# A change to a kernel

A Trainium2 kernel in Tile for eight cores. Each change is traced through the code before it is run; then its result is given, and at the end why.

## The inputs

From the reference program:

~~~python
kernel_name = 'mk_adj_preln_d2_adj_r2_d24bcc'
_drawn_inputs = setup_float32
def setup_float32(seed: int=0):
    np.random.seed(seed)
    _w = jnp.asarray
    def _rec_inputs():
        import jax
        import jax.numpy as jnp
        _gk = jax.random.key(0)
        x = -0.000929 + 1 * jax.random.normal(jax.random.fold_in(_gk, 1), (8192, 64), jnp.float32)
        _a = jax.random.bernoulli(jax.random.fold_in(_gk, 2), 0.000976562, (8192, 8192))
        _a = jnp.logical_or(_a, jnp.eye(8192, dtype=bool))
        _af = _a.astype(jnp.float32)
        _af = _af * jax.random.uniform(jax.random.fold_in(_gk, 3), (8192, 8192), jnp.float32, 0.05, 1)
        adj = _af
        return (x, adj)
    x, adj = _rec_inputs()
    def _L0_gnn_setup():
        import jax, jax.numpy as jnp
        import numpy as np
        P_DROP = 0.1
        key = jax.random.key(0)
        k1, k2, k3 = jax.random.split(key, 3)
        N, D = (8192, 64)
        x = jax.random.normal(k1, (N, D), dtype=jnp.float32)
        adj = jax.random.uniform(k2, (N, N), dtype=jnp.float32)
        u = jax.random.uniform(k3, (N, D), dtype=jnp.float32)
        return {'x': x, 'adj': adj, 'u': u}
    _L0_gnn_all = _L0_gnn_setup()
    _L0_gnn_in = {k: v for k, v in _L0_gnn_all.items() if k in ('u',)}
    del _L0_gnn_all
    def _L1_gnn_setup():
        import jax, jax.numpy as jnp
        import numpy as np
        HOP = 2
        N = 8192
        HIDDEN = 64
        key = jax.random.key(0)
        k1, k2, k3 = jax.random.split(key, 3)
        user_embs = jax.random.normal(k1, (N, HIDDEN), dtype=jnp.float32)
        adj = jax.random.uniform(k2, (N, N), dtype=jnp.float32)
        limit = float(np.sqrt(6.0 / (2 * HIDDEN + HIDDEN)))
        W = jax.random.uniform(k3, (HOP, 2 * HIDDEN, HIDDEN), dtype=jnp.float32, minval=-limit, maxval=limit)
        return {'user_embs': user_embs, 'adj': adj, 'W': W}
    _L1_gnn_all = _L1_gnn_setup()
    _L1_gnn_in = {k: v for k, v in _L1_gnn_all.items() if k in ('W',)}
    del _L1_gnn_all
    return {'x': x, 'adj': adj, 'L0_gnn_u': _L0_gnn_in['u'], 'L1_gnn_W': _L1_gnn_in['W']}
def setup_float32(seed=0):
    import zlib
    import numpy as np
    out = dict(_drawn_inputs(seed))
    spreads = {}
    factors = {}
    for name, (base, spread) in spreads.items():
        noise = np.random.default_rng([zlib.crc32(name.encode()), seed]).standard_normal(out[name].shape)
        drawn = base * np.exp(spread * noise) if base else spread * noise
        out[name] = jnp.asarray(drawn.astype(out[name].dtype))
    for name, factor in factors.items():
        out[name] = (out[name] * factor).astype(out[name].dtype)
    return out
def setup_inputs():
    return {k: jnp.asarray(v).astype(jnp.bfloat16) for k, v in setup_float32(0).items()}
~~~

## The kernel

This version passes the check below.

~~~python
import concourse.bass as bass
from concourse import mybir
from concourse.masks import make_identity
BF = mybir.dt.bfloat16
F32 = mybir.dt.float32
ALU = mybir.AluOpType
ACTF = mybir.ActivationFunctionType
AXX = mybir.AxisListType.X
EPS = 1e-05
NB = 8
def colbase(v):
    return 512 * (v % 2) + 128 * (v // 2)
def input_shard_spec():
    rows = (("core_a", "core_b", "hbm"), None)
    return {"x": rows, "adj": rows, "L0_gnn_u": rows}
def kernel(tc, ins, outs):
    nc = tc.nc
    x, adj, u, W = ins["x"], ins["adj"], ins["L0_gnn_u"], ins["L1_gnn_W"]
    out = outs[0]
    groups = [list(range(8))]
    adj_v = adj.rearrange("(g x v) (c a j) -> v g a x c j", v=NB, x=32, a=4, c=8)
    adj_c = adj.rearrange("(g x v) (c a j) -> v c a x g j", v=NB, x=32, a=4, c=8)
    with (
        tc.sbuf_pool(name="sb", bufs=1) as sb,
        tc.sbuf_pool(name="ld", bufs=5) as ld,
        tc.sbuf_pool(name="wk", bufs=2) as wk,
        tc.psum_pool(name="ps", bufs=1) as ps,
    ):
        xin = sb.tile([128, NB, 64], BF, name="xin")
        uin = sb.tile([128, NB, 64], BF, name="uin")
        eps = sb.tile([128, 1], F32, name="eps")
        mhalf = sb.tile([128, 1], F32, name="mhalf")
        warm = sb.tile([128, 1], F32, name="warm")
        wall = sb.tile([128, 4, 128], BF, name="wall")
        w1s = sb.tile([128, 64], BF, name="w1s")
        w1a, w1b, w2a, w2b = (wall[:, k, :] for k in range(4))
        ident = sb.tile([128, 128], BF, name="ident")
        aT = sb.tile([128, 32, 1024], F32, name="aT")
        aTb = aT[:].bitcast(BF).rearrange("p w (i q) -> p w i q", q=2)
        h0mine = sb.tile([128, NB, 64], BF, name="h0mine")
        h1mine = sb.tile([128, NB, 64], BF, name="h1mine")
        g2mine = sb.tile([128, NB, 64], BF, name="g2mine")
        fin = sb.tile([128, NB, 64], BF, name="fin")
        x1 = sb.tile([128, NB, 64], F32, name="x1")
        th = sb.tile([128, NB, 64], F32, name="th")
        h0 = sb.tile([128, 8, NB, 64], BF, name="h0")
        h1 = [sb.tile([128, 8, 64], BF, name=f"h1_{v}") for v in range(NB)]
        g2 = [sb.tile([128, 8, 2, 64], BF, name=f"g2_{k}") for k in range(4)]
        res = [sb.tile([128, 8, 4, 64], BF, name=f"res_{k}") for k in range(2)]
        h1T = sb.tile([128, 4, 128], BF, name="h1T")
        h2T = sb.tile([128, 4, 128], BF, name="h2T")
        shared = [h0[:]] + [t[:] for t in h1] + [t[:] for t in g2] + [t[:] for t in res]
        with tc.collective(replica_groups=groups, shared_outs=shared, sems=16) as cc, tc.manual_schedule():
            def gather(k, dst, src, acquire):
                inc = cc.remote_dma_broadcast_einops(dst, src, remote_sem=cc.sems[k], repeat="R p f -> S p R f")
                if acquire is not None:
                    cc.wait_inc(cc.sems[k], owed.pop(k, 0) + inc, acquire=[acquire])
                else:
                    owed[k] = owed.get(k, 0) + inc
            owed = {}
            def rows(v, g, nc_):
                t = ld.tile([128, 2048], BF, name="t")
                for a in range(4):
                    nc.sync.dma_start(
                        out=t[32 * a:32 * a + 32, :256 * nc_].rearrange("p (c j) -> p c j", c=nc_), in_=adj_v[v, g, a][:, :nc_]
                    )
                c0 = colbase(v) + 32 * g
                nc.vector.transpose(
                    out=aT[:, :4 * nc_, c0:c0 + 32].rearrange("p (c b) i -> p c b i", b=4),
                    in_=t[:, :256 * nc_].bitcast(F32).rearrange("p (c y b) -> p c b y", c=nc_, b=4),
                )
            def cols(v, c, t, eng, parts):
                for a in parts:
                    eng.dma_start(out=t[32 * a:32 * a + 32], in_=adj_c[v, c, a])
            def cols_early(v):
                us = [ld.tile([128, 4, 256], BF, name="u", bufs=2) for _ in range(2)]
                cols(v, 6, us[0], nc.gpsimd, range(4))
                cols(v, 7, us[1], nc.gpsimd, range(2))
                return us
            def flip(t, v, c):
                nc.vector.transpose(
                    out=aT[:, 4 * c:4 * c + 4, colbase(v):colbase(v) + 128].rearrange("p b (g x) -> p g b x", x=32),
                    in_=t[:].bitcast(F32).rearrange("p g (y b) -> p g b y", b=4),
                )
            nc.sync.dma_start(out=xin[:], in_=x.rearrange("(p v) d -> p v d", v=NB))
            nc.sync.dma_start(out=uin[:], in_=u.rearrange("(p v) d -> p v d", v=NB))
            nc.vector.memset(eps[:], EPS)
            nc.vector.memset(wall[:], 0.0)
            nc.vector.memset(mhalf[:], -0.5)
            nc.scalar.activation(out=warm[:], in_=eps[:], func=ACTF.Sqrt)
            s1 = sb.tile([128, NB], F32, name="s1")
            s2 = sb.tile([128, NB], F32, name="s2")
            xc, sq = x1, th
            keep = sb.tile([128, NB, 64], F32, name="keep")
            nc.vector.tensor_reduce(out=s1[:], in_=xin[:], axis=AXX, op=ALU.add)
            nc.vector.tensor_scalar(out=s1[:], in0=s1[:], scalar1=1.0 / 64, scalar2=None, op0=ALU.mult)
            nc.vector.tensor_tensor(out=xc[:], in0=xin[:], in1=s1[:].unsqueeze(2).broadcast_to([128, NB, 64]), op=ALU.subtract)
            nc.scalar.activation(out=sq[:], in_=xc[:], func=ACTF.Square)
            nc.vector.tensor_scalar(out=keep[:], in0=uin[:], scalar1=0.1, scalar2=1.0 / (1.0 - 0.1), op0=ALU.is_ge, op1=ALU.mult)
            nc.vector.tensor_reduce(out=s2[:], in_=sq[:], axis=AXX, op=ALU.add)
            nc.scalar.activation(out=s2[:], in_=s2[:], func=ACTF.Sqrt, bias=eps[:], scale=1.0 / 64)
            nc.vector.scalar_tensor_tensor(out=keep[:], in0=xc[:], scalar=0.0, in1=keep[:], op0=ALU.max, op1=ALU.mult)
            nc.vector.reciprocal(out=s2[:], in_=s2[:])
            nc.vector.tensor_tensor(out=h0mine[:], in0=keep[:], in1=s2[:].unsqueeze(2).broadcast_to([128, NB, 64]), op=ALU.mult)
            make_identity(nc, ident[:])
            gather(0, h0[:].rearrange("p c v d -> p c (v d)"), h0mine[:].rearrange("p v d -> p (v d)"), h0[:])
            agg = [[ps.tile([128, 256], F32, name=f"agg{k}{h}") for h in range(2)] for k in range(2)]
            agg_open = set()
            done = set()
            def hop1(vis, vj, last=False):
                for k in range(2):
                    for h in range(2):
                        vv = sorted(v // 2 for v in vis if v % 2 == k and v // 4 == h)
                        if not vv:
                            continue
                        lo, hi = vv[0], vv[-1] + 1
                        assert hi - lo == len(vv)
                        for c in range(8):
                            col = c % 2
                            nc.tensor.matmul(
                                agg[k][h][64 * col:64 * col + 64, 128 * (lo - 2 * h):128 * (hi - 2 * h)],
                                h1[vj][:, c, :], aTb[:, 4 * c + vj // 2, 512 * k + 128 * lo:512 * k + 128 * hi, vj % 2],
                                start=(k, h, col) not in agg_open, stop=last and c >= 6,
                                tile_position=(0, 64 * col), skip_group_check=True,
                            )
                            agg_open.add((k, h, col))
                for vi in vis:
                    assert (vi, vj) not in done
                    done.add((vi, vj))
            def hop1g(v, vj, g0, g1, cs=range(8)):
                k, h = v % 2, v // 4
                r0, r1 = colbase(v) + 32 * g0, colbase(v) + 32 * g1
                off = 512 * k + 256 * h
                for c in cs:
                    col = c % 2
                    nc.tensor.matmul(
                        agg[k][h][64 * col:64 * col + 64, r0 - off:r1 - off], h1[vj][:, c, :], aTb[:, 4 * c + vj // 2, r0:r1, vj % 2],
                        start=False, stop=False, tile_position=(0, 64 * col), skip_group_check=True,
                    )
            aggS = [[sb.tile([128, 256], BF, name=f"aggS{k}{h}") for h in range(2)] for k in range(2)]
            def close(h):
                nc.vector.tensor_copy(out=aggS[0][h][:], in_=agg[0][h][:])
                nc.scalar.copy(out=aggS[1][h][:], in_=agg[1][h][:])
            ys = {}
            def keep_warm(n):
                d = ps.tile([128, 512], F32, name="gp")
                for _ in range(n):
                    nc.tensor.matmul(d[:], ident[:], h0[:, 0, :, :].rearrange("p s d -> p (s d)"), start=True, stop=True)
            def hop0(v, c):
                if c == 0:
                    ys[v] = ps.tile([128, 64], F32, name="y", bufs=2)
                    nc.tensor.matmul(ys[v][:], ident[:], xin[:, v, :], start=True, stop=False)
                for s in range(NB):
                    nc.tensor.matmul(
                        ys[v][:], aTb[:, 4 * c + s // 2, colbase(v):colbase(v) + 128, s % 2], h0[:, c, s, :],
                        start=False, stop=(c == 7 and s == 7),
                    )
            def norm(v):
                y = ys[v]
                st = wk.tile([128, 6], F32, name="st")
                mv = wk.tile([128, 2], F32, name="mv")
                sd = wk.tile([128, 1], F32, name="sd")
                z = wk.tile([128, 64], F32, name="z")
                nc.vector.bn_stats(out=st[:], in_=y[:])
                nc.vector.bn_aggr(out=mv[:], in_=st[:])
                nc.vector.tensor_scalar(out=z[:], in0=y[:], scalar1=mv[:, 0:1], scalar2=0.0, op0=ALU.subtract, op1=ALU.max)
                nc.gpsimd.tensor_scalar(out=sd[:], in0=mv[:, 1:2], scalar1=EPS, scalar2=None, op0=ALU.add)
                nc.gpsimd.tensor_tensor(out=sd[:], in0=sd[:], in1=mhalf[:], op=ALU.pow)
                nc.gpsimd.tensor_tensor(out=h1mine[:, v, :], in0=z[:], in1=sd[:].broadcast_to([128, 64]), op=ALU.mult)
                gather(1 + v, h1[v][:], h1mine[:, v, :], h1[v][:])
                nc.scalar.copy(out=x1[:, v, :], in_=y[:])
            nl = {}
            def norm_last(v, part):
                y = ys[v]
                if part == 0:
                    st = wk.tile([128, 6], F32, name="st")
                    mv = wk.tile([128, 2], F32, name="mv")
                    sd = wk.tile([128, 1], F32, name="sd")
                    nc.vector.bn_stats(out=st[:], in_=y[:])
                    nc.vector.bn_aggr(out=mv[:], in_=st[:])
                    nc.scalar.activation(out=sd[:], in_=mv[:, 1:2], func=ACTF.Sqrt, bias=eps[:])
                    nl[v] = mv, sd
                else:
                    mv, sd = nl[v]
                    z = wk.tile([128, 64], F32, name="z")
                    nc.vector.tensor_scalar(out=z[:], in0=y[:], scalar1=mv[:, 0:1], scalar2=0.0, op0=ALU.subtract, op1=ALU.max)
                    nc.vector.reciprocal(out=sd[:], in_=sd[:])
                    nc.vector.tensor_scalar(out=h1mine[:, v, :], in0=z[:], scalar1=sd[:], scalar2=None, op0=ALU.mult)
                    gather(1 + v, h1[v][:], h1mine[:, v, :], h1[v][:])
                    nc.scalar.copy(out=x1[:, v, :], in_=y[:])
            def halves(out, lhsT, rhs, **kw):
                for k in range(2):
                    m = slice(64 * k, 64 * k + 64)
                    nc.tensor.matmul(out[m], lhsT[:, m], rhs, tile_position=(0, 64 * k), skip_group_check=True, **kw)
            def full(out, lhsT, rhs, **kw):
                nc.tensor.matmul(out, lhsT, rhs, skip_group_check=True, **kw)
            def flip_h1(vv, eng):
                tp = ps.tile([128, 128], F32, name="y", bufs=2)
                halves(tp[:], h1mine[:, 2 * vv:2 * vv + 2, :].rearrange("p k d -> p (k d)"), ident[:], start=True, stop=True)
                eng(out=h1T[:, vv, :], in_=tp[:])
            def full(out, lhsT, rhs, **kw):
                nc.tensor.matmul(out, lhsT, rhs, skip_group_check=True, **kw)
            def flip_h1(vv, eng):
                tp = ps.tile([128, 128], BF, name="y", bufs=2)
                nc.tensor.transpose(tp[:], h1mine[:, 2 * vv:2 * vv + 2, :].rearrange("p k d -> p (k d)"), ident[:])
                eng(out=h1T[:, vv, :], in_=tp[:])
            for v in range(NB):
                split = v > 5
                if v == 7:
                    us = cols_early(7)
                for g in range(4):
                    rows(v, g, 6 if split else 8)
                    if v in (1, 2, 3, 4) and g == 1:
                        norm(v - 1)
                    if (v, g) in ((5, 0), (6, 1)):
                        norm_last(v - 1, 0)
                        norm_last(v - 1, 1)
                    if v == 5 and g == 1:
                        us = cols_early(6)
                    if v == 7 and g < 2:
                        norm_last(6, g)
                if v == 4:
                    keep_warm(6)
                if v == 5:
                    hop1([0, 1, 2, 3, 4], 4)
                if v == 6:
                    for vj in range(5):
                        hop1g(6, vj, 0, 2, range(6))
                    hop1([0], 5)
                if split:
                    cols(v, 7, us[1], nc.sync, range(2, 4))
                    flip(us[0], v, 6)
                    flip(us[1], v, 7)
                if v == 7:
                    Wv = W.rearrange("k (s r) d -> r (k s) d", s=2)
                    for k in range(2):
                        lo = slice(64 * k, 64 * k + 64)
                        nc.gpsimd.dma_start(out=wall[lo, :, lo], in_=Wv)
                    for vj in range(6):
                        hop1g(7, vj, 0, 2, range(6))
                    hop1([0, 2], 6)
                    hop1([1], 6)
                for c in range(8):
                    hop0(v, c)
                if v % 2 == 0 and v > 0:
                    flip_h1(v // 2 - 1, nc.scalar.copy)
                if 0 < v < 5:
                    for vj in range(v - 1):
                        hop1([v], vj)
                    hop1(list(range(v + 1)), v - 1)
                if v == 5:
                    for vj in range(5):
                        hop1([5], vj)
                if v == 6:
                    for vj in range(5):
                        hop1g(6, vj, 2, 4, range(6))
                        hop1g(6, vj, 0, 4, range(6, 8))
                        done.add((6, vj))
                    hop1([2], 5)
                    hop1([4], 5)
                    hop1([1, 3], 5)
                    hop1([5], 5)
                    hop1([6], 5)
            aggLS = sb.tile([128, 4, 128], BF, name="aggLS")
            pre = ps.tile([128, 4, 128], F32, name="pre")
            gp = ps.tile([128, 4, 128], F32, name="gp")
            def bulk(h):
                for k in range(2):
                    nc.tensor.matmul(pre[64 * k:64 * k + 64, 2 * h:2 * h + 2, :].rearrange("p v t -> p (v t)"), w1s[:], aggS[k][h][:],
                                     start=h == 0, stop=False, tile_position=(0, 64 * k), skip_group_check=True)
                halves(pre[:, 2 * h:2 * h + 2, :].rearrange("p v t -> p (v t)"), w1b,
                       h1T[:, 2 * h:2 * h + 2, :].rearrange("p v t -> p (v t)"), start=False, stop=False)
            als = {}
            def last(p, cs=range(8)):
                if 0 in cs:
                    als[p] = ps.tile([128, 128], F32, name="y", bufs=2)
                for c in cs:
                    for k in range(2):
                        nc.tensor.matmul(
                            als[p][64 * k:64 * k + 64, :], h1[7][:, c, :], aTb[:, 4 * c + 3, 512 * k + 128 * p:512 * k + 128 * p + 128, 1],
                            start=c == 0, stop=c == 7, tile_position=(0, 64 * k), skip_group_check=True,
                        )
                if 7 in cs:
                    (nc.scalar.copy if p == 1 else nc.vector.tensor_copy)(out=aggLS[:, p, :], in_=als[p][:])
            def hidden(p):
                mm = full if p == 3 else halves
                mm(pre[:, p, :], w1a, aggLS[:, p, :], start=False, stop=True)
                nc.scalar.activation(out=h2T[:, p, :], in_=pre[:, p, :], func=ACTF.Tanh)
            def spread(p):
                mm = full if p > 1 else halves
                mm(gp[:, p, :], h2T[:, p, :], w2a, start=True, stop=True)
                nc.vector.tensor_copy(out=g2mine[:, 2 * p:2 * p + 2, :].rearrange("p v d -> p (v d)"), in_=gp[:, p, :])
                if p == 0:
                    for q in range(2):
                        gather((9, 15)[q], g2[0][:, :, q, :], g2mine[:, q, :], g2[0][:, :, q, :])
                    return
                gather(9 + p, g2[p][:].rearrange("p c v d -> p c (v d)"),
                       g2mine[:, 2 * p:2 * p + 2, :].rearrange("p v d -> p (v d)"), g2[p][:])
            for k in range(2):
                lo = slice(64 * k, 64 * k + 64)
                nc.scalar.copy(out=w1s[lo, :], in_=wall[lo, 0, lo])
            hop1([3], 6)
            norm_last(7, 0)
            norm_last(7, 1)
            close(0)
            nc.scalar.activation(out=warm[:], in_=eps[:], func=ACTF.Tanh)
            hop1([4, 5, 6], 6)
            for vj in range(5):
                hop1g(7, vj, 2, 4)
            bulk(0)
            hop1g(7, 5, 2, 4)
            flip_h1(3, nc.vector.tensor_copy)
            last(0)
            for vj in range(6):
                hop1g(7, vj, 0, 2, range(6, 8))
                done.add((7, vj))
            hop1([7], 6)
            hidden(0)
            last(1)
            spread(0)
            close(1)
            last(2)
            hidden(1)
            last(3)
            spread(1)
            bulk(1)
            hidden(2)
            assert len(done) == 56
            o = [ps.tile([128, 2, 64], F32, name=f"agg{k}{h}") for h in range(2) for k in range(2)]
            o6 = ps.tile([128, 2, 64], F32, name="y", bufs=2)
            oat = [o[v // 2][:, v % 2, :] for v in range(NB)]
            oat[6] = o6[:, 0, :]
            def hop2w(vv):
                nc.tensor.matmul(o[vv][:].rearrange("p k d -> p (k d)"), h2T[:, vv, :], w2b, start=True, stop=False, skip_group_check=True)
                if vv == 3:
                    nc.tensor.matmul(oat[6], h2T[:, vv, :], w2b[:, 0:64], start=True, stop=False, skip_group_check=True)
            def hop2(v, piece, last):
                for q in range(2):
                    for c in range(8):
                        nc.tensor.matmul(
                            oat[v], aTb[:, 4 * c + piece, colbase(v):colbase(v) + 128, q], g2[piece][:, c, q, :],
                            start=False, stop=last and c == 7 and q == 1, skip_group_check=True,
                        )
            def finish(v0, n):
                sl = slice(v0, v0 + n)
                oo = o[v0 // 2][:] if n == 2 else oat[v0].unsqueeze(1)
                nc.scalar.activation(out=th[:, sl, :], in_=oo, func=ACTF.Tanh)
                nc.vector.tensor_tensor(out=fin[:, sl, :], in0=th[:, sl, :], in1=x1[:, sl, :], op=ALU.add)
                dst = res[v0 // 4][:, :, v0 % 4:v0 % 4 + n, :]
                gather(13 + v0 // 4, dst.rearrange("p c v d -> p c (v d)"), fin[:, sl, :].rearrange("p v d -> p (v d)"),
                       res[v0 // 4][:] if v0 + n in (4, 8) else None)
            ov = out.rearrange("(c p h w) d -> h p c (w d)", c=8, h=2, w=4)
            for v in range(NB):
                if v % 2 == 0:
                    hop2w(v // 2)
                hop2(v, 0, False)
                if v == 0:
                    hidden(3)
                    spread(2)
                if v == 1:
                    spread(3)
            for v in range(NB):
                for piece in range(1, 4):
                    hop2(v, piece, piece == 3)
                if v in (1, 3, 5):
                    finish(v - 1, 2)
                if v > 5:
                    finish(v, 1)
                if v in (3, 7):
                    nc.sync.dma_start(out=ov[v // 4], in_=res[v // 4][:].rearrange("p c w d -> p c (w d)"))
~~~

## The check

Each version is built for the chip and then run in the instruction-level simulator with its race detector on. The run must end, and the outputs must be finite and agree with the reference within bounds. A version can fail by a data race, a semaphore race, a deadlock, NaN or inf, wrong values, a read of memory that it has not written, or a refusal by the build. The simulator fills memory that was never written with NaN and refuses most reads of bytes that still belong to an earlier tile. Tile gives a tile its slot at its first write; tiles of one tag take their slots in the order in which the code first writes them, while other ready work may be reordered; a deadlock over slots is found when the kernel is built. The race detector takes semaphore waits and drains, with what follows from them, as order. Queue order serves between TensorE's matmuls and transposes, except in the row-tile case below; on another engine it does not order a compute instruction's write after an earlier compute instruction's read, whatever the distance. It also counts as data races, when nothing orders them, two engines on one PSUM bank and 32-partition quadrant, reads included; two matmuls from different row tiles of one tiling mode into one bank and quadrant; and two Pool instructions in which different Q7 cores both read or both write the same 16 partitions, the cores being counted from each operand's start partition. A wait on an engine's compute instruction covers its earlier compute instructions. Most reads of SBUF or PSUM bytes last written under another tensor's name are refused, padding included.

## Change 1, to the kernel above

~~~diff
--- before.py
+++ after.py
@@ -10,6 +10,8 @@
 NB = 8
 def colbase(v):
     return 512 * (v % 2) + 128 * (v // 2)
+def row(v):
+    return 4 * (v // 4) + 2 * (v % 2) + (v // 2) % 2
 def input_shard_spec():
     rows = (("core_a", "core_b", "hbm"), None)
     return {"x": rows, "adj": rows, "L0_gnn_u": rows}
@@ -46,13 +48,18 @@
         h0 = sb.tile([128, 8, NB, 64], BF, name="h0")
         h1 = [sb.tile([128, 8, 64], BF, name=f"h1_{v}") for v in range(NB)]
         g2 = [sb.tile([128, 8, 2, 64], BF, name=f"g2_{k}") for k in range(4)]
-        res = [sb.tile([128, 8, 4, 64], BF, name=f"res_{k}") for k in range(2)]
+        res = [sb.tile([128, 8, 4, 64], BF, name="res_0")]
+        resg = [sb.tile([64, 2, 8, 2, 64], BF, name=f"resg_{k}") for k in range(2)]
+        x1p = sb.tile([128, 4, 64], F32, name="x1p")
+        finp = sb.tile([128, 4, 64], BF, name="finp")
+        thp = sb.tile([128, 4, 64], F32, name="thp")
         h1T = sb.tile([128, 4, 128], BF, name="h1T")
         h2T = sb.tile([128, 4, 128], BF, name="h2T")
-        shared = [h0[:]] + [t[:] for t in h1] + [t[:] for t in g2] + [t[:] for t in res]
-        with tc.collective(replica_groups=groups, shared_outs=shared, sems=16) as cc, tc.manual_schedule():
-            def gather(k, dst, src, acquire):
-                inc = cc.remote_dma_broadcast_einops(dst, src, remote_sem=cc.sems[k], repeat="R p f -> S p R f")
+        shared = [t[:] for t in resg] + [h0[:]] + [t[:] for t in h1] + [t[:] for t in g2] + [t[:] for t in res]
+        with tc.collective(replica_groups=groups, shared_outs=shared, sems=18) as cc, tc.manual_schedule():
+            def gather(k, dst, src, acquire, repeat="R p f -> S p R f"):
+                sizes = {"v": 2} if "(v x)" in repeat else None
+                inc = cc.remote_dma_broadcast_einops(dst, src, remote_sem=cc.sems[k], repeat=repeat, sizes=sizes)
                 if acquire is not None:
                     cc.wait_inc(cc.sems[k], owed.pop(k, 0) + inc, acquire=[acquire])
                 else:
@@ -62,7 +69,7 @@
                 t = ld.tile([128, 2048], BF, name="t")
                 for a in range(4):
                     nc.sync.dma_start(
-                        out=t[32 * a:32 * a + 32, :256 * nc_].rearrange("p (c j) -> p c j", c=nc_), in_=adj_v[v, g, a][:, :nc_]
+                        out=t[32 * a:32 * a + 32, :256 * nc_].rearrange("p (c j) -> p c j", c=nc_), in_=adj_v[row(v), g, a][:, :nc_]
                     )
                 c0 = colbase(v) + 32 * g
                 nc.vector.transpose(
@@ -71,7 +78,7 @@
                 )
             def cols(v, c, t, eng, parts):
                 for a in parts:
-                    eng.dma_start(out=t[32 * a:32 * a + 32], in_=adj_c[v, c, a])
+                    eng.dma_start(out=t[32 * a:32 * a + 32], in_=adj_c[row(v), c, a])
             def cols_early(v):
                 us = [ld.tile([128, 4, 256], BF, name="u", bufs=2) for _ in range(2)]
                 cols(v, 6, us[0], nc.gpsimd, range(4))
@@ -119,7 +126,7 @@
                             col = c % 2
                             nc.tensor.matmul(
                                 agg[k][h][64 * col:64 * col + 64, 128 * (lo - 2 * h):128 * (hi - 2 * h)],
-                                h1[vj][:, c, :], aTb[:, 4 * c + vj // 2, 512 * k + 128 * lo:512 * k + 128 * hi, vj % 2],
+                                h1[vj][:, c, :], aTb[:, 4 * c + row(vj) // 2, 512 * k + 128 * lo:512 * k + 128 * hi, row(vj) % 2],
                                 start=(k, h, col) not in agg_open, stop=last and c >= 6,
                                 tile_position=(0, 64 * col), skip_group_check=True,
                             )
@@ -134,7 +141,7 @@
                 for c in cs:
                     col = c % 2
                     nc.tensor.matmul(
-                        agg[k][h][64 * col:64 * col + 64, r0 - off:r1 - off], h1[vj][:, c, :], aTb[:, 4 * c + vj // 2, r0:r1, vj % 2],
+                        agg[k][h][64 * col:64 * col + 64, r0 - off:r1 - off], h1[vj][:, c, :], aTb[:, 4 * c + row(vj) // 2, r0:r1, row(vj) % 2],
                         start=False, stop=False, tile_position=(0, 64 * col), skip_group_check=True,
                     )
             aggS = [[sb.tile([128, 256], BF, name=f"aggS{k}{h}") for h in range(2)] for k in range(2)]
@@ -149,7 +156,7 @@
             def hop0(v, c):
                 if c == 0:
                     ys[v] = ps.tile([128, 64], F32, name="y", bufs=2)
-                    nc.tensor.matmul(ys[v][:], ident[:], xin[:, v, :], start=True, stop=False)
+                    nc.tensor.matmul(ys[v][:], ident[:], xin[:, row(v), :], start=True, stop=False)
                 for s in range(NB):
                     nc.tensor.matmul(
                         ys[v][:], aTb[:, 4 * c + s // 2, colbase(v):colbase(v) + 128, s % 2], h0[:, c, s, :],
@@ -261,6 +268,12 @@
                     hop1([1, 3], 5)
                     hop1([5], 5)
                     hop1([6], 5)
+            def shuffle(v):
+                k, b = v % 2, (v // 2) % 2
+                for e in range(2):
+                    nc.sync.dma_start(out=x1p[64 * b:64 * b + 64, 2 * k + e, :], in_=x1[e::2, v, :])
+            for v in range(4, 7):
+                shuffle(v)
             aggLS = sb.tile([128, 4, 128], BF, name="aggLS")
             pre = ps.tile([128, 4, 128], F32, name="pre")
             gp = ps.tile([128, 4, 128], F32, name="gp")
@@ -302,6 +315,7 @@
             hop1([3], 6)
             norm_last(7, 0)
             norm_last(7, 1)
+            shuffle(7)
             close(0)
             nc.scalar.activation(out=warm[:], in_=eps[:], func=ACTF.Tanh)
             hop1([4, 5, 6], 6)
@@ -326,45 +340,67 @@
             bulk(1)
             hidden(2)
             assert len(done) == 56
-            o = [ps.tile([128, 2, 64], F32, name=f"agg{k}{h}") for h in range(2) for k in range(2)]
-            o6 = ps.tile([128, 2, 64], F32, name="y", bufs=2)
-            oat = [o[v // 2][:, v % 2, :] for v in range(NB)]
-            oat[6] = o6[:, 0, :]
+            o = [ps.tile([128, 2, 64], F32, name=f"agg{k}0") for k in range(2)]
+            og = [ps.tile([128, 64], F32, name=f"agg{k}1") for k in range(2)] + [ps.tile([128, 64], F32, name="y", bufs=2) for k in range(2)]
             def hop2w(vv):
                 nc.tensor.matmul(o[vv][:].rearrange("p k d -> p (k d)"), h2T[:, vv, :], w2b, start=True, stop=False, skip_group_check=True)
-                if vv == 3:
-                    nc.tensor.matmul(oat[6], h2T[:, vv, :], w2b[:, 0:64], start=True, stop=False, skip_group_check=True)
-            def hop2(v, piece, last):
+            def hop2gw():
+                for g in range(4):
+                    k, e = divmod(g, 2)
+                    nc.tensor.matmul(
+                        og[g][:], h2T[:, 2:4, :].rearrange("p v t -> p (v t)")[:, e::2], w2b[:, 64 * k:64 * k + 64],
+                        start=True, stop=False, skip_group_check=True,
+                    )
+            def hop2(acc, lhsT, piece, last):
                 for q in range(2):
+                    r = row(2 * piece + q)
                     for c in range(8):
                         nc.tensor.matmul(
-                            oat[v], aTb[:, 4 * c + piece, colbase(v):colbase(v) + 128, q], g2[piece][:, c, q, :],
+                            acc, lhsT(4 * c + r // 2, r % 2), g2[piece][:, c, q, :],
                             start=False, stop=last and c == 7 and q == 1, skip_group_check=True,
                         )
-            def finish(v0, n):
-                sl = slice(v0, v0 + n)
-                oo = o[v0 // 2][:] if n == 2 else oat[v0].unsqueeze(1)
-                nc.scalar.activation(out=th[:, sl, :], in_=oo, func=ACTF.Tanh)
+            def block(v):
+                return o[v // 2][:, v % 2, :], lambda w, q: aTb[:, w, colbase(v):colbase(v) + 128, q]
+            def granule(g):
+                c0 = 512 * (g // 2) + 256 + g % 2
+                return og[g][:], lambda w, q: aTb[:, w, c0:c0 + 255:2, q]
+            def finish(vv):
+                sl = slice(2 * vv, 2 * vv + 2)
+                nc.scalar.activation(out=th[:, sl, :], in_=o[vv][:], func=ACTF.Tanh)
                 nc.vector.tensor_tensor(out=fin[:, sl, :], in0=th[:, sl, :], in1=x1[:, sl, :], op=ALU.add)
-                dst = res[v0 // 4][:, :, v0 % 4:v0 % 4 + n, :]
-                gather(13 + v0 // 4, dst.rearrange("p c v d -> p c (v d)"), fin[:, sl, :].rearrange("p v d -> p (v d)"),
-                       res[v0 // 4][:] if v0 + n in (4, 8) else None)
+                gather(13, res[0][:, :, vv::2, :], fin[:, sl, :], res[0][:] if vv == 1 else None, "R p v d -> S p R v d")
+            def finish_g(g):
+                nc.scalar.activation(out=thp[:, g, :], in_=og[g][:], func=ACTF.Tanh)
+                nc.vector.tensor_tensor(out=finp[:, g, :], in0=thp[:, g, :], in1=x1p[:, g, :], op=ALU.add)
+                k, e = divmod(g, 2)
+                gather((14, 14, 16, 17)[g], resg[k][:, e, :, :, :], finp[:, g, :], (None, resg[0][:], resg[1][:, 0], resg[1][:, 1])[g],
+                       "R (v x) d -> S x R v d")
+            def store(h, k, es):
+                for e in es:
+                    nc.sync.dma_start(out=og_[k, e], in_=resg[k][:, e].rearrange("p c b d -> p c (b d)"))
+            og_ = out.rearrange("(c x e h k b) d -> h k e x c (b d)", c=8, e=2, h=2, k=2, b=2)[1]
             ov = out.rearrange("(c p h w) d -> h p c (w d)", c=8, h=2, w=4)
-            for v in range(NB):
+            for v in range(4):
                 if v % 2 == 0:
                     hop2w(v // 2)
-                hop2(v, 0, False)
+                hop2(*block(v), 0, False)
                 if v == 0:
                     hidden(3)
                     spread(2)
                 if v == 1:
                     spread(3)
-            for v in range(NB):
+            hop2gw()
+            for g in range(4):
+                hop2(*granule(g), 0, False)
+            for v in range(4):
                 for piece in range(1, 4):
-                    hop2(v, piece, piece == 3)
-                if v in (1, 3, 5):
-                    finish(v - 1, 2)
-                if v > 5:
-                    finish(v, 1)
-                if v in (3, 7):
-                    nc.sync.dma_start(out=ov[v // 4], in_=res[v // 4][:].rearrange("p c w d -> p c (w d)"))
+                    hop2(*block(v), piece, piece == 3)
+                if v % 2:
+                    finish(v // 2)
+            nc.sync.dma_start(out=ov[0], in_=res[0][:].rearrange("p c w d -> p c (w d)"))
+            for g in range(4):
+                for piece in range(1, 4):
+                    hop2(*granule(g), piece, piece == 3)
+                finish_g(g)
+                if g > 0:
+                    store(1, g // 2, (0, 1) if g == 1 else (g % 2,))
~~~

### Trace

1. The hunks in order.
   - `row(v)` is a new helper.
   - Tiles: `res_1` (4096 bytes a partition) goes. `resg_0`, `resg_1` (`[64, 2, 8, 2, 64]` BF), `x1p`, `finp` and `thp` come, all in pool `sb`. `shared` gains `resg`, and `sems=18`.
   - `gather` takes `repeat` and `sizes`.
   - `rows` and `cols` index `adj_v[row(v), ...]` and `adj_c[row(v), ...]`.
   - `hop1` and `hop1g` index `aTb` by `row(vj)`. `hop0` reads `xin[:, row(v), :]`.
   - `shuffle(v)` makes sync DMAs from `x1` into `x1p`, for v = 4..6 after the loop and for 7 after `norm_last(7, 1)`.
   - The tail: `o` on tags `agg00` and `agg10`; `og` on `agg01`, `agg11` and two `y` slots; `hop2gw`, `granule`, `finish_g` and `store`; semaphores 13, 14, 16 and 17.

2. `row` by hand for v = 0..7 gives 0, 2, 1, 3, 4, 6, 5, 7, a permutation. Position v now holds node row(v). `rows` writes node row(v) at `colbase(v)`, and the two `cols` reads agree. Are columns still node-indexed where needed? `hop0` multiplies `h0[:, c, s, :]`, in natural node order from `xin`, by column s at `4 * c + s // 2`, `s % 2`, which is right, and the residual is `xin[:, row(v), :]`. `h1[vj]` is position-indexed, so its adjacency column must be node row(vj), which `row(vj) // 2` and `row(vj) % 2` select. `last` keeps `4 * c + 3` and `1`; row(7) = 7, so it agrees. In `hop2`, `r = row(2 * piece + q)`: for piece 1, q 0 that is row(2) = 1, word 4c, half 1. `g2[1][:, c, 0, :]` is position 2. Closed.

3. Do the granules address the right columns? k, e = divmod(g, 2), and `c0 = 512 * (g // 2) + 256 + g % 2`. For g = 0 the columns are 256, 258, ..., 510: the even p of position 4 (256..383), then of position 6 (384..511), 128 in all. For g = 3, c0 = 769 and the slice ends at 1024, the last column being 1023, which is in bounds. Output partition is 64b + x with p = 2x + e. In `hop2gw`, `h2T[:, 2:4, :]` flattened holds pairs 2 and 3. Taking `e::2` gives the same 64b + x order, and `w2b[:, 64 * k:64 * k + 64]` selects half k of the block-diagonal weight. The orders match.

4. Does `x1p` follow that order? `x1p[64 * b:64 * b + 64, 2 * k + e, :]` takes `x1[e::2, v, :]`. v = 4, 5, 6, 7 give (k, b) = (0,0), (1,0), (0,1), (1,1). Four values of v and two of e fill all four planes on 128 partitions before `finish_g`. `x1[:, 4..6]` is written by `nc.scalar.copy` in `norm_last` before the calls, and `x1[:, 7]` before `shuffle(7)`. The partition step of 2 is in dim 0 of a DMA, not of a compute operand. Closed.

5. PSUM. Banks: four `agg` tags, `gp`, `pre` and two `y`, which makes 8, as before. `o` on `agg00`/`agg10` follows the reads in `close(0)`; `og[0]`, `og[1]` follow `close(1)`. `og[2]`, `og[3]` take the two `y` slots after `als[2]` and `als[3]`, which `last(2)` and `last(3)` have copied out. Does one granule's `start=True` clear another's bits? Each `og[g]` has its own bank, so no. ScalarE reads `og[0]` while TensorE writes `og[1]`, which is another bank. `hop2gw` needs `h2T[:, 3, :]`, and `hidden(3)` was issued at v == 0. No fault.

6. Semaphores. In use: 0; 1..8; 9..12; 15; 13; 14; 16; 17, at most 17 under `sems=18`. Granules 0 and 1 share 14. The first call leaves its increment in `owed` and the second waits for the sum, so no partial count passes. 13 works likewise for vv = 0 and 1. `store` for g = 1 reads `resg[0]` planes 0 and 1; g = 2 reads plane 0 of `resg[1]`; g = 3 plane 1. Each comes after its acquire.

7. Output. `finish(vv)` writes `res[0][:, :, vv::2, :]`: vv = 0 gives nodes 0 and 2, vv = 1 gives 1 and 3, as row(0..3) demands. `og_` splits an output row as c·1024 + 16x + 8e + 4h + 2k + b, so p = 2x + e and node 4 + 2k + b, equal to row(v). `resg[k][:, e]` has shape [64, 8, 2, 64], merged to [64, 8, 128], which is the shape of `og_[k, e]`.

8. The gather `"R (v x) d -> S x R v d"` reads source partition 64v + x into partition x. If it were lowered as one source pattern with v as a later dim, the Trainium skill's DMA page warns that later dims do not step partitions. The body of `remote_dma_broadcast_einops` is left out, so this stays open.

9. SBUF space, in bytes a partition. A 64-partition tile still costs its bytes on all 128.
   - `aT`: 32·1024·4 = 131072.
   - `xin`, `uin`, `wall`, `h0mine`, `h1mine`, `g2mine`, `fin`, `h1T`, `h2T`, `aggLS`: 10·1024 = 10240, running 141312.
   - `w1s` 128 and `ident` 256: 141696.
   - `x1`, `th`, `keep`: 3·2048, 147840.
   - `aggS`: 4·512, 149888.
   - `h0` 8192, `h1` 8·1024, `g2` 4·2048: 174464.
   - `res_0` 4096: 178560.
   - `resg`: each 2·8·2·64·2 = 4096, two make 8192: 186752.
   - `x1p` 1024, `finp` 512, `thp` 1024: 189312.
   - `ld`: `t` 5·4096 = 20480, `u` 2·2048 = 4096: 213888.
   - `wk`, two each of `st` 24, `mv` 8, `sd` 4, `z` 256: 584; `eps`, `mhalf`, `warm`, `s1`, `s2`: 76. Total 214548 without padding.

10. The limit. The SBUF page of the Trainium skill gives 224 KiB active less 16 KiB of descriptor scratch, about 208 KiB, 212992 bytes. The kernel issues DMAs from `nc.gpsimd`, which use that scratch. Before the change the sum is 214548 − 6656 = 207892, which fits with about 5100 to spare. The growth is 8192 + 2560 − 4096 = 6656, so the new sum is over by 1556 bytes. Could dead tiles give room back? All of `sb`, `ld` and `wk` are open in one `with` to the end, and every name is its own tag with its own slots, so `keep` or `uin` returns nothing to `resg`. The suspicion follows through: the pools do not fit.

11. Weighing. The index permutation, PSUM reuse and semaphore counts close. The SBUF total exceeds the usable size by about 1.5 KiB, which depends on no schedule and is met at the build, before anything runs. The split-partition gather is a possible later fault. The uncertainty is whether the builder's limit is exactly 212992 bytes. The forecast is a refusal by the build for lack of space.

Verdict before the run: the build refuses it (chance of passing: 30 in 100).

### Result

The version was refused by the build.

~~~text
ValueError: Not enough space for pool "ld" with 24 kb per partition, max_allocated=0 in MemoryType.SB. There was 22.8125 kb per partition left
Pool allocated at kernel.py:39
~~~

## Trying a fix

Step 10 found it: `sb` leaves 22.8125 kb where `ld` asks 24 kb, and `wk` still needs about 0.7 kb. Some 1.9 kb must go. `x1p`, `finp` and `thp` (2560 bytes) fit inside `keep`, `fin` and `th`, whose needed planes are idle by then.

~~~diff
--- before.py
+++ after.py
@@ -51,7 +51,4 @@
         res = [sb.tile([128, 8, 4, 64], BF, name="res_0")]
         resg = [sb.tile([64, 2, 8, 2, 64], BF, name=f"resg_{k}") for k in range(2)]
-        x1p = sb.tile([128, 4, 64], F32, name="x1p")
-        finp = sb.tile([128, 4, 64], BF, name="finp")
-        thp = sb.tile([128, 4, 64], F32, name="thp")
         h1T = sb.tile([128, 4, 128], BF, name="h1T")
         h2T = sb.tile([128, 4, 128], BF, name="h2T")
@@ -272,5 +269,5 @@
                 k, b = v % 2, (v // 2) % 2
                 for e in range(2):
-                    nc.sync.dma_start(out=x1p[64 * b:64 * b + 64, 2 * k + e, :], in_=x1[e::2, v, :])
+                    nc.sync.dma_start(out=keep[64 * b:64 * b + 64, 2 * k + e, :], in_=x1[e::2, v, :])
             for v in range(4, 7):
                 shuffle(v)
@@ -371,8 +368,8 @@
                 gather(13, res[0][:, :, vv::2, :], fin[:, sl, :], res[0][:] if vv == 1 else None, "R p v d -> S p R v d")
             def finish_g(g):
-                nc.scalar.activation(out=thp[:, g, :], in_=og[g][:], func=ACTF.Tanh)
-                nc.vector.tensor_tensor(out=finp[:, g, :], in0=thp[:, g, :], in1=x1p[:, g, :], op=ALU.add)
+                nc.scalar.activation(out=th[:, 4 + g, :], in_=og[g][:], func=ACTF.Tanh)
+                nc.vector.tensor_tensor(out=fin[:, 4 + g, :], in0=th[:, 4 + g, :], in1=keep[:, g, :], op=ALU.add)
                 k, e = divmod(g, 2)
-                gather((14, 14, 16, 17)[g], resg[k][:, e, :, :, :], finp[:, g, :], (None, resg[0][:], resg[1][:, 0], resg[1][:, 1])[g],
+                gather((14, 14, 16, 17)[g], resg[k][:, e, :, :, :], fin[:, 4 + g, :], (None, resg[0][:], resg[1][:, 0], resg[1][:, 1])[g],
                        "R (v x) d -> S x R v d")
             def store(h, k, es):
~~~

With 2560 bytes returned, `ld` finds about 25.3 kb, takes 24, and `wk` fits in the rest with roughly 640 bytes over. `keep` is last read for `h0mine`, and planes 4..7 of `th` and `fin` have no other late use, so Tile orders the reuse. The remaining risk is what the refusal hid: the gather that splits its source partitions, and the eighteen semaphores. Chance of passing: 77 in 100.

The patched version passed the check.

The run confirms that the pools now fit, and the split-partition gather and the eighteen semaphores drew no objection; the version was not run on a chip. The patch cures the fault for the check and keeps the whole change. It gives up the separate buffers: `shuffle` now writes `keep`, so its DMAs must follow that tile's early accesses. If more room were needed, `uin` is idle after `keep` is first computed.

## Why change 1 failed

The rule is that all pools open together must fit in one partition's usable bytes, and a tile on 64 partitions reserves its bytes on all 128. The limit of about 208 KiB is on the SBUF page of the Trainium skill. The full charge for a 64-partition tile is borne out by the refusal: at half charge for `resg`, about 4 kb more than the reported 22.8125 kb would have been left. Before change 1 the tail used `res_1` and planes of `x1`, `th` and `fin` that already existed, 6656 bytes less, and both `ld` and `wk` fitted.

On a chip. The build refuses this version, so no program exists and nothing reaches a chip.

The trace in hindsight. The forecast was right. Steps 9 and 10 decided it: the 64-partition tiles charged in full and the growth of 6656 stand on recount, and the refusal agrees with a limit near 212992. One remark in step 1 is false and without effect: `gather` takes only `repeat` and sets `sizes` inside. The 1556 excess of step 10 is unpadded; with the small tiles padded it is larger. Step 10 is right that an idle tile returns nothing by itself; the patched version gets the room by writing into idle tiles under their own names. The refusal settles the doubt in step 11 whether the limit was close enough to bind. Step 8 rested on the left-out body of `remote_dma_broadcast_einops`; the patched version keeps that split-partition gather and passes in the simulator, so the checker has no objection to it. What a chip makes of it is not run.

To carry over. When a change adds SBUF tiles to a nearly full kernel, add up all open pools in bytes a partition, charging a 64-partition tile its full per-partition size. An idle tile frees nothing by itself, but a later buffer can be written into its planes.
